# A change to a kernel

A Trainium2 kernel in raw Bass. Each change is traced through the code before it is run; then its result is given, and at the end why.

## The inputs

The reference program's inputs, by name, type and shape:

~~~text
dense_ctx: float32 [1024, 16]
ids: int32 [1024, 32]
tbl_0: float32 [1250, 32]
tbl_1: float32 [12500, 32]
tbl_2: float32 [1250, 32]
tbl_3: float32 [1000, 32]
tbl_4: float32 [1250, 32]
tbl_5: float32 [1000, 32]
tbl_6: float32 [125000, 32]
tbl_7: float32 [125000, 32]
tbl_8: float32 [125000, 32]
tbl_9: float32 [125000, 32]
tbl_10: float32 [1250, 32]
tbl_11: float32 [125000, 32]
tbl_12: float32 [12500, 32]
tbl_13: float32 [12500, 32]
tbl_14: float32 [1250, 32]
tbl_15: float32 [1250, 32]
tbl_16: float32 [1000, 32]
tbl_17: float32 [125000, 32]
tbl_18: float32 [12500, 32]
tbl_19: float32 [125000, 32]
tbl_20: float32 [1000, 32]
tbl_21: float32 [1250, 32]
tbl_22: float32 [12500, 32]
tbl_23: float32 [1250, 32]
tbl_24: float32 [12500, 32]
tbl_25: float32 [1000, 32]
tbl_26: float32 [1250, 32]
tbl_27: float32 [1000, 32]
tbl_28: float32 [1250, 32]
tbl_29: float32 [1000, 32]
tbl_30: float32 [1250, 32]
tbl_31: float32 [1250, 32]
W_top1: float32 [272, 512]
b_top1: float32 [512]
W_top2: float32 [512, 256]
b_top2: float32 [256]
W_top3: float32 [256, 1]
L0_rec_filter_0: float32 [1, 1024, 128]
L0_rec_filter_1: float32 [1, 4096, 128]
~~~

## The kernel

This version passes the check below.

~~~python
from contextlib import ExitStack
import concourse.bass as bass
from concourse import mybir
ALU = mybir.AluOpType
ACT = mybir.ActivationFunctionType
AX = mybir.AxisListType
F32 = mybir.dt.float32
F32R = mybir.dt.float32r
I32 = mybir.dt.int32
P = 128
B = 1024
F = 32
D = 32
N = 128
ND = 16
H1, H2 = 512, 256
TILES = B // P
DC = 4
COLS = DC * P
QS = D // DC
NCH = TILES * QS
XROW = D * P
U0 = 5
NJ = F // 4
NI = N // 32
NZ = 8
NS = 7
NDMA = 16
WHOLE, POOL, DVE = "whole", "GpSimd", "VectorE"
KINDS_0 = (POOL, WHOLE, POOL)
KINDS_1 = (POOL, DVE, POOL, WHOLE)
DVE_LAG, ACT_LAG, LOW_LAG = 9, 5, 2
class Unit:
    def __init__(self, count, layer, ahead, js, i):
        self.layer, self.ahead, self.js, self.i = layer, ahead, js, i
        self.kind = KINDS_0[js[0] // 2] if layer == 0 else KINDS_1[i]
        self.split = self.kind != WHOLE
        self.n, self.s, self.low = count["unit"], count["split"], count[self.kind]
        count["unit"] += 1
        count["split"] += self.split
        count[self.kind] += 1
def section(count, more):
    one = [Unit(count, 1, 0, (0, 1), i) for i in range(NI)]
    if more:
        one += layer_0(count, 1)
    for j in range(2, NJ, 2):
        one += [Unit(count, 1, 0, (j, j + 1), i) for i in range(NI)]
    return one
def layer_0(count, ahead):
    return [Unit(count, 0, ahead, js, 0) for js in ((0, 1), (2, 3), (4,))]
def build(nc, dense_ctx, ids, tables, W_top1, b_top1, W_top2, b_top2, W_top3, filter_0, filter_1, out):
    START = {"unit": 0, "split": 0, WHOLE: 0, POOL: 0, DVE: 0}
    first = layer_0(START, 0)
    PER = {k: 0 for k in START}
    sections = [section(PER, True) for _ in range(QS)]
    ending = {k: 0 for k in START}
    last_sections = [section(ending, q < QS - 1) for q in range(QS)]
    tile_units = [u for sec in sections for u in sec]
    last_units = [u for sec in last_sections for u in sec]
    assert PER["unit"] % NZ == 0 and PER["split"] % NS == 0
    END0 = NI + 2
    HALF1 = NI + 3 + NI - 1
    SEC = len(sections[0])
    def before(t, u, back, splits):
        if u in first:
            return None
        here = last_units if isinstance(t, int) and t == TILES - 1 else tile_units
        if splits:
            here = [v for v in here if v.split]
        k = (u.s if splits else u.n) - back
        if k >= 0:
            return t, here[k]
        if isinstance(t, int) and t == 0:
            early = [v for v in first if v.split or not splits]
            return (None, early[k]) if -k <= len(early) else None
        here = [v for v in tile_units if v.split or not splits]
        return t - 1, here[k]
    def units_by(t, k):
        return k + 1 if t is None else START["unit"] + PER["unit"] * t + k + 1
    def splits_by(t, u):
        return u.s + 1 if t is None else START["split"] + PER["split"] * t + u.s + 1
    def lows_by(t, u):
        return u.low + 1 if t is None else START[u.kind] + PER[u.kind] * t + u.low + 1
    def body_sections(last):
        return last_sections if last else sections
    split0 = [j for j in range(U0) if KINDS_0[j // 2] != WHOLE]
    whole0 = [j for j in range(U0) if KINDS_0[j // 2] == WHOLE]
    split1 = [(j, i) for j in range(NJ) for i in range(NI) if KINDS_1[i] != WHOLE]
    whole1 = [(j, i) for j in range(NJ) for i in range(NI) if KINDS_1[i] == WHOLE]
    whole_at = {(0, j, 0): k for k, j in enumerate(whole0)}
    whole_at.update({(1, j, i): len(whole0) + k for k, (j, i) in enumerate(whole1)})
    split_at = {(0, j, 0): k for k, j in enumerate(split0)}
    split_at.update({(1, j, i): len(split0) + k for k, (j, i) in enumerate(split1)})
    with ExitStack() as ctx:
        def sb(name, shape, dt=F32):
            return ctx.enter_context(nc.sbuf_tensor(name, shape, dt))
        def ps(name, shape):
            return ctx.enter_context(nc.psum_tensor(name, shape, F32))
        def sem(name):
            return ctx.enter_context(nc.semaphore(name))
        x_dram = nc.dram_tensor("x_dram", [TILES, 2 * F, XROW], F32)
        y_dram = nc.dram_tensor("y_dram", [2, N, COLS], F32)
        idx = sb("idx", [P, F], I32)
        rows = sb("rows", [P, F * D])
        xt = sb("xt", [P, 2, COLS])
        xs = [sb(f"xs{p}", [P, NJ, COLS]) for p in range(2)]
        xp = [sb(f"xp{p}", [P, 1, COLS]) for p in range(2)]
        yr = [sb(f"yr{p}", [P, NI, COLS]) for p in range(2)]
        y0 = [sb(f"y0{p}", [P, COLS]) for p in range(2)]
        z = sb("z", [P, NZ, 2, COLS])
        zh = sb("zh", [P, NS, 2, COLS], F32R)
        zl = sb("zl", [P, NS, 2, COLS], F32R)
        w_whole = sb("w_whole", [P, len(whole_at), N])
        wh = sb("wh", [P, len(split_at), N], F32R)
        wl = sb("wl", [P, len(split_at), N], F32R)
        acc0 = sb("acc0", [P, COLS])
        acc1 = sb("acc1", [P, COLS])
        sum0 = sb("sum0", [P, P])
        sum1 = sb("sum1", [P, P])
        dense_t = sb("dense_t", [P, B])
        w1 = sb("w1", [P, 3, H1])
        w2 = sb("w2", [P, H1 // P, H2])
        w3 = sb("w3", [P, H2 // P])
        b1 = sb("b1", [P, H1 // P])
        b2 = sb("b2", [P, H2 // P])
        h1 = sb("h1", [P, H1 // P, P])
        h2 = sb("h2", [P, H2 // P, P])
        ident = sb("ident", [P, P])
        y_out = sb("y_out", [1, P])
        w1_raw = [yr[p][:, :, :].rearrange("p i (j n) -> p i j n", n=N) for p in range(2)]
        w0_raw = xs[1][:, 0:2, :].rearrange("p a (j n) -> p (a j) n", n=N)
        w0_swap = xs[1][:, 2:3, :].rearrange("p a (j n) -> p (a j) n", n=N)
        dense = xp[1][:, 0, 0:P]
        dense_turn = xp[1][:, 0, P:2 * P]
        ps_t = ps("ps_t", [P, 2, COLS])
        ps_0 = [ps(f"ps_0{p}", [P, COLS]) for p in range(2)]
        ps_1 = [ps(f"ps_1{p}", [P, COLS]) for p in range(2)]
        ps_h1 = ps("ps_h1", [P, COLS])
        ps_h2 = ps("ps_h2", [P, COLS])
        ps_y = ps_h2[0:1, H2:H2 + P]
        idx_loaded = sem("idx_loaded")
        gathered = sem("gathered")
        t_filled = sem("t_filled")
        t_copied = sem("t_copied")
        x_written = sem("x_written")
        xs_low = [sem(f"xs_low{p}") for p in range(2)]
        xs_high = [sem(f"xs_high{p}") for p in range(2)]
        xp_loaded = [sem(f"xp_loaded{p}") for p in range(2)]
        yr_loaded = [sem(f"yr_loaded{p}") for p in range(2)]
        y_written = sem("y_written")
        z_made = sem("z_made")
        zh_made = sem("zh_made")
        zl_made = {DVE: sem("zl_dve"), POOL: sem("zl_pool")}
        unit_done = sem("unit_done")
        y0_made = sem("y0_made")
        acc0_made = sem("acc0_made")
        acc1_made = sem("acc1_made")
        sum0_made = sem("sum0_made")
        sum1_made = sem("sum1_made")
        ident_zero = sem("ident_zero")
        ident_made = sem("ident_made")
        w0_zeros = sem("w0_zeros")
        pad_zeros = sem("pad_zeros")
        w0_loaded = sem("w0_loaded")
        w1_loaded = sem("w1_loaded")
        mlp_loaded = sem("mlp_loaded")
        dense_loaded = sem("dense_loaded")
        dense_turned = sem("dense_turned")
        dense_copied = sem("dense_copied")
        dense_ready = sem("dense_ready")
        w0_summed = sem("w0_summed")
        wh_made = sem("wh_made")
        w_ready = sem("w_ready")
        h1_filled = sem("h1_filled")
        h1_made = sem("h1_made")
        h2_filled = sem("h2_filled")
        h2_made = sem("h2_made")
        y_filled = sem("y_filled")
        y_made = sem("y_made")
        out_written = sem("out_written")
        def slot_n(t, u):
            return (u.n if t is None else START["unit"] + u.n) % NZ
        def slot_s(t, u):
            return (u.s if t is None else START["split"] + u.s) % NS
        def filter_loads():
            f0, f1 = filter_0[0], filter_1[0]
            loads0, loads1 = [], []
            for shift in range(F):
                j, s = shift // 4, shift % 4
                for lo, hi, wrap in ((0, F - shift, 0), (F - shift, F, F)):
                    if hi <= lo:
                        continue
                    part, k = slice(32 * s + lo, 32 * s + hi), hi - lo
                    if shift <= 16:
                        r = lo * 33 + shift - wrap
                        loads0.append((w0_raw[part, j, :], f0[r:r + 33 * (k - 1) + 1:33, :]))
                    if 0 < shift < 16:
                        r = lo * 33 + 32 * (shift - wrap)
                        loads0.append((w0_swap[part, j, :], f0[r:r + 33 * (k - 1) + 1:33, :]))
                    r = lo * 129 + 128 * (shift - wrap)
                    src = bass.AP(f1.tensor, f1.offset + r * N, [[129 * N, k], [32 * N, NI], [1, N]])
                    loads1.append((w1_raw[j // 4][part, :, j % 4, :], src))
            return loads0, loads1
        loads0, loads1 = filter_loads()
        block = ctx.enter_context(nc.Block())
        @block.sync
        def _(sp):
            def load_idx(t):
                sp.dma_start(idx[:, :], ids[bass.ds(t * P, P), :]).then_inc(idx_loaded, NDMA)
            def load_xs(t, q, j0, loaded):
                src = x_dram[t, 0:1, q * COLS:(q + 1) * COLS]
                for s in range(4):
                    shifted = bass.AP(src.tensor, src.offset + (4 * j0 + s) * XROW,
                                      [[XROW, F], [4 * XROW, NJ // 2], [1, COLS]])
                    sp.dma_start(xs[q % 2][32 * s:32 * s + 32, j0:j0 + NJ // 2, :], shifted).then_inc(
                        loaded[q % 2], NDMA)
            def load_xp(t, q):
                for s in range(4):
                    sp.dma_start(xp[q % 2][32 * s:32 * s + 32, 0, :],
                                 x_dram[t, 0:F, q * COLS:(q + 1) * COLS]).then_inc(xp_loaded[q % 2], NDMA)
            def load_yr(c, p):
                sp.wait_ge(y_written, NDMA * (c + 1))
                for s in range(4):
                    sp.dma_start(yr[p][32 * s:32 * s + 32, :, :],
                                 y_dram[p].rearrange("(i f) c -> f i c", f=32)).then_inc(yr_loaded[p], NDMA)
            load_idx(0)
            sp.wait_ge(w0_zeros, 1)
            for dst, src in loads0:
                sp.dma_start(dst, src).then_inc(w0_loaded, NDMA)
            sp.wait_ge(x_written, 2 * NDMA)
            load_xp(0, 0)
            load_xs(0, 0, 0, xs_low)
            load_xs(0, 0, NJ // 2, xs_high)
            sp.wait_ge(w_ready, 1)
            sp.wait_ge(dense_ready, TILES * NDMA)
            load_xp(0, 1)
            load_xs(0, 1, 0, xs_low)
            load_xs(0, 1, NJ // 2, xs_high)
            load_yr(0, 0)
            def body(t, zero, last):
                for q in range(QS):
                    c = QS * t + q
                    here = SEC * q
                    more1 = not (last and q == QS - 1)
                    more2 = not (last and q >= QS - 2)
                    if q == 0 and not last:
                        sp.wait_ge(gathered, NDMA * F * (t + 1))
                        load_idx(t + 1)
                    if more1:
                        if not (zero and q == 0):
                            sp.wait_ge(z_made, units_by(t, here - 1))
                            load_xs(t if q < QS - 1 else t + 1, (q + 1) % QS, NJ // 2, xs_high)
                        load_yr(c + 1, (q + 1) % 2)
                    if more2:
                        sp.wait_ge(z_made, units_by(t, here + HALF1))
                        t2 = t if q < QS - 2 else t + 1
                        if q == QS - 2:
                            sp.wait_ge(x_written, 2 * NDMA * (t + 2))
                        load_xp(t2, (q + 2) % QS)
                        load_xs(t2, (q + 2) % QS, 0, xs_low)
            body(0, True, False)
            with sp.Fori(1, TILES - 1) as t:
                body(t, False, False)
            body(TILES - 1, False, True)
            sp.wait_ge(out_written, NDMA * TILES)
        @block.gpsimd
        def _(pool):
            def gather(f):
                nc.gpsimd.indirect_dma_start(
                    out=rows[:, f * D:(f + 1) * D], out_offset=None, in_=tables[f][:, :],
                    in_offset=bass.IndirectOffsetOnAxis(ap=idx[:, f:f + 1], axis=0)).then_inc(gathered, NDMA)
            def low_part(t, u):
                k = len(u.js)
                pool.wait_ge(zh_made, splits_by(t, u))
                old = before(t, u, NS, True)
                if old:
                    pool.wait_ge(unit_done, units_by(old[0], old[1].n))
                nc.gpsimd.tensor_tensor(zl[:, slot_s(t, u), 0:k, :], z[:, slot_n(t, u), 0:k, :],
                                        zh[:, slot_s(t, u), 0:k, :].bitcast(F32),
                                        ALU.subtract).then_inc(zl_made[POOL], 1)
            nc.gpsimd.memset(ident[:, :], 0.0).then_inc(ident_zero, 1)
            pool.wait_ge(ident_zero, 1)
            nc.gpsimd.affine_select(out=ident[:, :], in_=ident[:, :], compare_op=ALU.not_equal, fill=1.0, base=0,
                                    pattern=[[-1, P]], channel_multiplier=1).then_inc(ident_made, 1)
            pool.wait_ge(idx_loaded, NDMA)
            for f in range(F):
                gather(f)
            for u in first:
                if u.kind == POOL:
                    low_part(None, u)
            def body(t, last):
                f = 0
                for q in range(QS):
                    for k, u in enumerate(body_sections(last)[q]):
                        if u.kind != POOL:
                            continue
                        fetch = not last and q < 5 and k >= NI and f < F
                        if fetch and f == 0:
                            pool.wait_ge(idx_loaded, NDMA * (t + 2))
                            pool.wait_ge(t_filled, t + 1)
                        low_part(t, u)
                        if fetch:
                            gather(f)
                            f += 1
                assert last or f == F
            body(0, False)
            with pool.Fori(1, TILES - 1) as t:
                body(t, False)
            body(TILES - 1, True)
        @block.scalar
        def _(act):
            def high_part(t, u):
                k = len(u.js)
                act.wait_ge(z_made, units_by(t, u.n))
                old = before(t, u, NS, True)
                if old:
                    act.wait_ge(unit_done, units_by(old[0], old[1].n))
                nc.scalar.activation(zh[:, slot_s(t, u), 0:k, :], z[:, slot_n(t, u), 0:k, :],
                                     ACT.Copy).then_inc(zh_made, 1)
            def store_x(t):
                act.wait_ge(t_filled, t + 1)
                if not (isinstance(t, int) and t == 0):
                    act.wait_ge(x_written, 2 * NDMA * t)
                for k in range(2):
                    ins = nc.scalar.activation(xt[:, k, :], ps_t[:, k, :], ACT.Copy)
                ins.then_inc(t_copied, 1)
                act.wait_ge(t_copied, t + 1)
                for r in (0, F):
                    act.dma_start(x_dram[t, r:r + F, :].rearrange("f (g c) -> (f g) c", g=4),
                                  xt[:, :, :].rearrange("p a c -> p (a c)")).then_inc(x_written, NDMA)
            def relu_0(t, c, p, u, early):
                if not early:
                    act.wait_ge(acc0_made, c - 1)
                    act.wait_ge(y_written, NDMA * (c - 1))
                act.wait_ge(unit_done, units_by(t, u.n))
                nc.scalar.activation(y0[p][:, :], ps_0[p][:, :], ACT.Relu).then_inc(y0_made, 1)
                act.wait_ge(y0_made, c + 1)
                act.dma_start(y_dram[p], y0[p][:, :]).then_inc(y_written, NDMA)
            def relu_h1(t):
                act.wait_ge(h1_filled, t + 1)
                for m in range(H1 // P):
                    ins = nc.scalar.activation(h1[:, m, :], ps_h1[:, m * P:(m + 1) * P], ACT.Relu, bias=b1[:, m:m + 1])
                ins.then_inc(h1_made, 1)
            def relu_h2(t):
                act.wait_ge(h2_filled, t + 1)
                for m in range(H2 // P):
                    ins = nc.scalar.activation(h2[:, m, :], ps_h2[:, m * P:(m + 1) * P], ACT.Relu, bias=b2[:, m:m + 1])
                ins.then_inc(h2_made, 1)
            def store_y(t):
                if not (isinstance(t, int) and t == 0):
                    act.wait_ge(out_written, NDMA * t)
                act.wait_ge(y_filled, t + 1)
                nc.scalar.activation(y_out[:, :], ps_y, ACT.Copy).then_inc(y_made, 1)
                act.wait_ge(y_made, t + 1)
                act.dma_start(out[bass.ds(t * P, P), :].rearrange("b a -> a b"), y_out[:, :]).then_inc(out_written, NDMA)
            for dst, src in loads1:
                act.dma_start(dst, src).then_inc(w1_loaded, NDMA)
            act.dma_start(dense.rearrange("p (k c) -> p k c", c=ND),
                          dense_ctx.rearrange("(k p) c -> p k c", p=P)).then_inc(dense_loaded, NDMA)
            act.dma_start(w1[:, 0:2, :], W_top1[0:2 * P, :].rearrange("(k p) n -> p k n", p=P)).then_inc(mlp_loaded, NDMA)
            act.dma_start(w2[:, :, :], W_top2.rearrange("(k p) n -> p k n", p=P)).then_inc(mlp_loaded, NDMA)
            act.dma_start(w3[:, :], W_top3.rearrange("(k p) a -> p (k a)", p=P),
                          allow_slow_non_contiguous=True).then_inc(mlp_loaded, NDMA)
            act.dma_start(b1[:, :], b_top1.rearrange("(k p) -> p k", p=P),
                          allow_slow_non_contiguous=True).then_inc(mlp_loaded, NDMA)
            act.dma_start(b2[:, :], b_top2.rearrange("(k p) -> p k", p=P),
                          allow_slow_non_contiguous=True).then_inc(mlp_loaded, NDMA)
            act.wait_ge(pad_zeros, 1)
            act.dma_start(w1[0:ND, 2, :], W_top1[2 * P:2 * P + ND, :]).then_inc(mlp_loaded, NDMA)
            act.wait_ge(dense_turned, 1)
            nc.scalar.activation(dense_turn, ps_t[:, 1, 0:P], ACT.Copy).then_inc(dense_copied, 1)
            act.wait_ge(dense_copied, 1)
            for k in range(TILES):
                act.dma_start(dense_t[0:ND, k * P:(k + 1) * P], dense_turn[ND * k:ND * k + ND, :]).then_inc(
                    dense_ready, NDMA)
            act.wait_ge(w0_summed, 1)
            for j in split0:
                nc.scalar.activation(wh[:, split_at[0, j, 0], :], w0_raw[:, j, :], ACT.Copy).then_inc(wh_made, 1)
            act.wait_ge(w1_loaded, NDMA * len(loads1))
            for j, i in split1:
                nc.scalar.activation(wh[:, split_at[1, j, i], :], w1_raw[j // 4][:, i, j % 4, :],
                                     ACT.Copy).then_inc(wh_made, 1)
            store_x(0)
            for u in first:
                if u.split:
                    high_part(None, u)
            relu_0(None, 0, 0, first[-1], True)
            def body(t, zero, last):
                for q in range(QS):
                    c = QS * t + q
                    for k, u in enumerate(body_sections(last)[q]):
                        if u.split:
                            high_part(t, u)
                        if k == END0 + ACT_LAG and not (last and q == QS - 1):
                            relu_0(t, c + 1, (q + 1) % 2, body_sections(last)[q][END0], zero and q == 0)
                        if q == 5 and k == 3 + ACT_LAG and not last:
                            store_x(t + 1)
                        if not zero:
                            if (q, k) == H1_RELU:
                                relu_h1(t - 1)
                            if (q, k) == H2_RELU:
                                relu_h2(t - 1)
                            if (q, k) == Y_COPY:
                                store_y(t - 1)
            body(0, True, False)
            with act.Fori(1, TILES - 1) as t:
                body(t, False, False)
            body(TILES - 1, False, True)
            relu_h1(TILES - 1)
            relu_h2(TILES - 1)
            store_y(TILES - 1)
        @block.vector
        def _(dve):
            def product(t, u, q):
                k = len(u.js)
                t1 = 0 if t is None else t
                c_mod = q + u.ahead
                p = c_mod % 2
                loads = 4 * NDMA * (QS // 2 * t1 + c_mod // 2 + 1)
                if u.layer == 0 and u.js[0] == 0:
                    dve.wait_ge(xp_loaded[p], loads)
                    dve.wait_ge(xs_low[p], loads)
                if u.layer == 0 and u.js[0] == 4:
                    dve.wait_ge(xs_high[p], loads)
                if u.layer == 1 and u.js[0] == 0 and u.i == 0:
                    dve.wait_ge(yr_loaded[p], loads)
                old = before(t, u, NZ, False)
                if old:
                    if old[1].split:
                        dve.wait_ge(zl_made[old[1].kind], lows_by(*old))
                    else:
                        dve.wait_ge(unit_done, units_by(old[0], old[1].n))
                other = xp[p][:, 0:1, :] if u.layer == 0 else yr[p][:, u.i:u.i + 1, :]
                nc.vector.tensor_tensor(z[:, slot_n(t, u), 0:k, :], xs[p][:, u.js[0]:u.js[0] + k, :],
                                        other.broadcast_to((P, k, COLS)), ALU.mult).then_inc(z_made, 1)
            def low_part(t, u):
                k = len(u.js)
                dve.wait_ge(zh_made, splits_by(t, u))
                old = before(t, u, NS, True)
                if old:
                    dve.wait_ge(unit_done, units_by(old[0], old[1].n))
                nc.vector.tensor_tensor(zl[:, slot_s(t, u), 0:k, :], z[:, slot_n(t, u), 0:k, :],
                                        zh[:, slot_s(t, u), 0:k, :].bitcast(F32),
                                        ALU.subtract).then_inc(zl_made[DVE], 1)
            def add_0(c, p, starts):
                dve.wait_ge(y0_made, c + 1)
                if starts:
                    nc.vector.tensor_copy(acc0[:, :], y0[p][:, :]).then_inc(acc0_made, 1)
                else:
                    dve.wait_ge(acc0_made, c)
                    nc.vector.tensor_tensor(acc0[:, :], acc0[:, :], y0[p][:, :], ALU.add).then_inc(acc0_made, 1)
            def add_1(t, c, p, end, starts):
                dve.wait_ge(unit_done, units_by(t, end))
                if starts:
                    nc.vector.tensor_scalar(acc1[:, :], ps_1[p][:, :], 0.0, None, ALU.max).then_inc(acc1_made, 1)
                else:
                    dve.wait_ge(acc1_made, c)
                    nc.vector.scalar_tensor_tensor(out=acc1[:, :], in0=ps_1[p][:, :], scalar=0.0, in1=acc1[:, :],
                                                   op0=ALU.max, op1=ALU.add).then_inc(acc1_made, 1)
            def finish_sum(t, acc, acc_made, total, total_made):
                dve.wait_ge(acc_made, QS * (t + 1))
                if not (isinstance(t, int) and t == 0):
                    dve.wait_ge(h1_filled, t)
                nc.vector.tensor_reduce(total[:, :], acc[:, :].rearrange("p (e b) -> p b e", b=P), AX.X,
                                        ALU.add).then_inc(total_made, 1)
            nc.vector.memset(w0_raw[:, U0 - 1, :], 0.0)
            nc.vector.memset(w0_swap[:, 0, :], 0.0).then_inc(w0_zeros, 1)
            nc.vector.memset(w1[:, 2, :], 0.0)
            nc.vector.memset(dense_t[:, :], 0.0).then_inc(pad_zeros, 1)
            dve.wait_ge(w0_loaded, NDMA * len(loads0))
            nc.vector.tensor_tensor(w0_raw[:, 0:4, :], w0_raw[:, 0:4, :], w0_swap[:, 0:4, :],
                                    ALU.add).then_inc(w0_summed, 1)
            dve.wait_ge(w0_summed, 1)
            for j in whole0:
                nc.vector.tensor_copy(w_whole[:, whole_at[0, j, 0], :], w0_raw[:, j, :])
            for j in split0:
                k = split_at[0, j, 0]
                dve.wait_ge(wh_made, k + 1)
                nc.vector.tensor_tensor(wl[:, k, :], w0_raw[:, j, :], wh[:, k, :].bitcast(F32), ALU.subtract)
            dve.wait_ge(w1_loaded, NDMA * len(loads1))
            for j, i in whole1:
                nc.vector.tensor_copy(w_whole[:, whole_at[1, j, i], :], w1_raw[j // 4][:, i, j % 4, :])
            for j, i in split1:
                k = split_at[1, j, i]
                dve.wait_ge(wh_made, k + 1)
                ins = nc.vector.tensor_tensor(wl[:, k, :], w1_raw[j // 4][:, i, j % 4, :],
                                              wh[:, k, :].bitcast(F32), ALU.subtract)
            ins.then_inc(w_ready, 1)
            for u in first:
                product(None, u, 0)
            add_0(0, 0, True)
            def body(t, zero, last):
                waiting = []
                for q in range(QS):
                    c = QS * t + q
                    for k, u in enumerate(body_sections(last)[q]):
                        product(t, u, q)
                        while waiting and u.n - waiting[0].n >= LOW_LAG:
                            low_part(t, waiting.pop(0))
                        if u.kind == DVE:
                            waiting.append(u)
                        if k == DVE_LAG and not (zero and q == 0):
                            add_1(t, c - 1, (q + 1) % 2, SEC * q - 1, q == 1)
                            if q == 0:
                                finish_sum(t - 1, acc1, acc1_made, sum1, sum1_made)
                        if k == END0 + DVE_LAG and not (last and q == QS - 1):
                            add_0(c + 1, (q + 1) % 2, q == QS - 1)
                            if q == QS - 2:
                                finish_sum(t, acc0, acc0_made, sum0, sum0_made)
                while waiting:
                    low_part(t, waiting.pop(0))
            body(0, True, False)
            with dve.Fori(1, TILES - 1) as t:
                body(t, False, False)
            body(TILES - 1, False, True)
            add_1(TILES - 1, NCH - 1, 1, len(last_units) - 1, False)
            finish_sum(TILES - 1, acc1, acc1_made, sum1, sum1_made)
        @block.tensor
        def _(pe):
            def transpose_x(t):
                pe.wait_ge(gathered, NDMA * F * (t + 1))
                if not (isinstance(t, int) and t == 0):
                    pe.wait_ge(t_copied, t)
                for e in range(8):
                    ins = nc.tensor.matmul(ps_t[:, e // 4, e % 4 * P:(e % 4 + 1) * P], rows[:, e:F * D:8],
                                           ident[:, :], start=True, stop=True, is_transpose=True)
                ins.then_inc(t_filled, 1)
            def unit(t, u, q):
                c = (0 if t is None else QS * t) + q + u.ahead
                p = (q + u.ahead) % 2
                at = ps_0[p] if u.layer == 0 else ps_1[p]
                begins = u.js[0] == 0 and u.i == 0
                ends = u.js[-1] == U0 - 1 if u.layer == 0 else (u.js[-1] == NJ - 1 and u.i == NI - 1)
                early = (t is None or (isinstance(t, int) and t == 0)) and q + u.ahead < 2
                if begins and not early:
                    pe.wait_ge(y0_made if u.layer == 0 else acc1_made, c - 1)
                if not u.split:
                    pe.wait_ge(z_made, units_by(t, u.n))
                    for k, j in enumerate(u.js):
                        ins = nc.tensor.matmul(at[:, :], w_whole[:, whole_at[u.layer, j, u.i], :],
                                               z[:, slot_n(t, u), k, :],
                                               start=begins and k == 0, stop=ends and j == u.js[-1])
                else:
                    r = slot_s(t, u)
                    pe.wait_ge(zh_made, splits_by(t, u))
                    for k, j in enumerate(u.js):
                        w = split_at[u.layer, j, u.i]
                        nc.tensor.matmul(at[:, :], wh[:, w, :], zh[:, r, k, :], start=begins and k == 0, stop=False)
                        nc.tensor.matmul(at[:, :], wl[:, w, :], zh[:, r, k, :], start=False, stop=False)
                    pe.wait_ge(zl_made[u.kind], lows_by(t, u))
                    for k, j in enumerate(u.js):
                        w = split_at[u.layer, j, u.i]
                        ins = nc.tensor.matmul(at[:, :], wh[:, w, :], zl[:, r, k, :], start=False,
                                               stop=ends and j == u.js[-1])
                ins.then_inc(unit_done, 1)
            def perceptron_1(t):
                pe.wait_ge(sum0_made, t + 1)
                pe.wait_ge(sum1_made, t + 1)
                for m in range(H1 // P):
                    for k, x in ((0, sum0[:, :]), (1, sum1[:, :]), (2, dense_t[:, bass.ds(t * P, P)])):
                        ins = nc.tensor.matmul(ps_h1[:, m * P:(m + 1) * P], w1[:, k, m * P:(m + 1) * P], x,
                                               start=k == 0, stop=k == 2)
                ins.then_inc(h1_filled, 1)
            def perceptron_2(t):
                pe.wait_ge(h1_made, t + 1)
                for m in range(H2 // P):
                    for k in range(H1 // P):
                        ins = nc.tensor.matmul(ps_h2[:, m * P:(m + 1) * P], w2[:, k, m * P:(m + 1) * P], h1[:, k, :],
                                               start=k == 0, stop=k == H1 // P - 1)
                ins.then_inc(h2_filled, 1)
            def perceptron_3(t):
                pe.wait_ge(h2_made, t + 1)
                for k in range(H2 // P):
                    ins = nc.tensor.matmul(ps_y, w3[:, k:k + 1], h2[:, k, :], start=k == 0, stop=k == H2 // P - 1)
                ins.then_inc(y_filled, 1)
            pe.wait_ge(ident_made, 1)
            pe.wait_ge(dense_loaded, NDMA)
            nc.tensor.matmul(ps_t[:, 1, 0:P], dense, ident[:, :], start=True, stop=True,
                             is_transpose=True).then_inc(dense_turned, 1)
            pe.wait_ge(dense_copied, 1)
            transpose_x(0)
            pe.wait_ge(w_ready, 1)
            for u in first:
                unit(None, u, 0)
            def body(t, zero, last):
                if not zero:
                    pass
                for q in range(QS):
                    for k, u in enumerate(body_sections(last)[q]):
                        unit(t, u, q)
                        if q == 5 and k == 3 and not last:
                            transpose_x(t + 1)
                        if not zero:
                            if (q, k) == H1_MM:
                                perceptron_1(t - 1)
                            if (q, k) == H2_MM:
                                perceptron_2(t - 1)
                            if (q, k) == Y_MM:
                                perceptron_3(t - 1)
            body(0, True, False)
            pe.wait_ge(mlp_loaded, 6 * NDMA)
            pe.wait_ge(dense_ready, TILES * NDMA)
            with pe.Fori(1, TILES - 1) as t:
                body(t, False, False)
            body(TILES - 1, False, True)
            perceptron_1(TILES - 1)
            perceptron_2(TILES - 1)
            perceptron_3(TILES - 1)
H1_MM, H1_RELU = (0, 14), (1, 1)
H2_MM, H2_RELU = (1, 8), (1, 14)
Y_MM, Y_COPY = (2, 2), (2, 8)
_TABLES = [f"tbl_{f}" for f in range(F)]
_INS = (["dense_ctx", "ids"] + _TABLES
        + ["W_top1", "b_top1", "W_top2", "b_top2", "W_top3", "L0_rec_filter_0", "L0_rec_filter_1"])
def kernel(**inputs):
    import numpy as np
    from concourse import bacc
    from concourse.bass_utils import run_bass_kernel_spmd
    nc = bacc.Bacc("TRN2", target_bir_lowering=False, num_devices=1)
    arrays, aps = {}, {}
    for name in _INS:
        a = np.ascontiguousarray(inputs[name])
        arrays[f"in_{name}"] = a
        aps[name] = nc.dram_tensor(f"in_{name}", a.shape, mybir.dt.from_np(a.dtype), kind="ExternalInput").ap()
    out = nc.dram_tensor("out_y", (B, 1), F32, kind="ExternalOutput").ap()
    build(nc, aps["dense_ctx"], aps["ids"], [aps[k] for k in _TABLES], aps["W_top1"], aps["b_top1"],
          aps["W_top2"], aps["b_top2"], aps["W_top3"], aps["L0_rec_filter_0"], aps["L0_rec_filter_1"], out)
    r = run_bass_kernel_spmd(nc, [arrays], core_ids=[0])
    return r.results[0]["out_y"]
~~~

## The check

Each version is built for the chip and then run in the instruction-level simulator with its race detector on. The run must end, and the outputs must be finite and agree with the reference within bounds. A version can fail by a data race, a semaphore race, a deadlock, NaN or inf, wrong values, a read of memory that it has not written, or a refusal by the build. The simulator fills memory that was never written with NaN and refuses most reads of bytes that still belong to an earlier tile.

## Change 1, to the kernel above

~~~diff
--- before.py
+++ after.py
@@ -30,6 +30,7 @@
 KINDS_0 = (POOL, WHOLE, POOL)
 KINDS_1 = (POOL, DVE, POOL, WHOLE)
 DVE_LAG, ACT_LAG, LOW_LAG = 9, 5, 2
+EARLY = 12
 class Unit:
     def __init__(self, count, layer, ahead, js, i):
         self.layer, self.ahead, self.js, self.i = layer, ahead, js, i
@@ -100,6 +101,9 @@
             return ctx.enter_context(nc.semaphore(name))
         x_dram = nc.dram_tensor("x_dram", [TILES, 2 * F, XROW], F32)
         y_dram = nc.dram_tensor("y_dram", [2, N, COLS], F32)
+        f0_m = nc.dram_tensor("f0_m", [F, 2 * F, N], F32)
+        f0_h = nc.dram_tensor("f0_h", [2 * F, F, N], F32)
+        f1_h = nc.dram_tensor("f1_h", [2 * F, N, N], F32)
         idx = sb("idx", [P, F], I32)
         rows = sb("rows", [P, F * D])
         xt = sb("xt", [P, 2, COLS])
@@ -161,6 +165,8 @@
         ident_made = sem("ident_made")
         w0_zeros = sem("w0_zeros")
         pad_zeros = sem("pad_zeros")
+        f0_doubled = sem("f0_doubled")
+        f1_doubled = sem("f1_doubled")
         w0_loaded = sem("w0_loaded")
         w1_loaded = sem("w1_loaded")
         mlp_loaded = sem("mlp_loaded")
@@ -182,26 +188,19 @@
             return (u.n if t is None else START["unit"] + u.n) % NZ
         def slot_s(t, u):
             return (u.s if t is None else START["split"] + u.s) % NS
-        def filter_loads():
-            f0, f1 = filter_0[0], filter_1[0]
-            loads0, loads1 = [], []
-            for shift in range(F):
-                j, s = shift // 4, shift % 4
-                for lo, hi, wrap in ((0, F - shift, 0), (F - shift, F, F)):
-                    if hi <= lo:
-                        continue
-                    part, k = slice(32 * s + lo, 32 * s + hi), hi - lo
-                    if shift <= 16:
-                        r = lo * 33 + shift - wrap
-                        loads0.append((w0_raw[part, j, :], f0[r:r + 33 * (k - 1) + 1:33, :]))
-                    if 0 < shift < 16:
-                        r = lo * 33 + 32 * (shift - wrap)
-                        loads0.append((w0_swap[part, j, :], f0[r:r + 33 * (k - 1) + 1:33, :]))
-                    r = lo * 129 + 128 * (shift - wrap)
-                    src = bass.AP(f1.tensor, f1.offset + r * N, [[129 * N, k], [32 * N, NI], [1, N]])
-                    loads1.append((w1_raw[j // 4][part, :, j % 4, :], src))
-            return loads0, loads1
-        loads0, loads1 = filter_loads()
+        def w0_load(s):
+            src = f0_m[0:1, 0, :]
+            rows_hm = bass.AP(src.tensor, src.offset + s * N, [[(2 * F + 1) * N, F], [4 * N, U0 if s == 0 else 4], [1, N]])
+            src = f0_h[0:1, 0, :]
+            j0 = 1 if s == 0 else 0
+            rows_mh = bass.AP(src.tensor, src.offset + (4 * j0 + s) * F * N, [[(F + 1) * N, F], [4 * F * N, 4 - j0], [1, N]])
+            part = slice(32 * s, 32 * s + 32)
+            return (w0_raw[part, 0:(U0 if s == 0 else 4), :], rows_hm), (w0_swap[part, j0:4, :], rows_mh)
+        def w1_load(s, half, i):
+            src = f1_h[0:1, 0, :]
+            of = bass.AP(src.tensor, src.offset + ((16 * half + s) * N + 32 * i) * N,
+                         [[(N + 1) * N, F], [4 * N * N, 4], [1, N]])
+            return w1_raw[half][32 * s:32 * s + 32, i, :, :], of
         block = ctx.enter_context(nc.Block())
         @block.sync
         def _(sp):
@@ -224,9 +223,15 @@
                     sp.dma_start(yr[p][32 * s:32 * s + 32, :, :],
                                  y_dram[p].rearrange("(i f) c -> f i c", f=32)).then_inc(yr_loaded[p], NDMA)
             load_idx(0)
+            f0 = filter_0[0].rearrange("(h m) n -> h m n", m=F)
+            for r in (0, F):
+                sp.dma_start(f0_m[:, r:r + F, :], f0).then_inc(f0_doubled, NDMA)
+                sp.dma_start(f0_h[r:r + F, :, :], f0).then_inc(f0_doubled, NDMA)
             sp.wait_ge(w0_zeros, 1)
-            for dst, src in loads0:
-                sp.dma_start(dst, src).then_inc(w0_loaded, NDMA)
+            sp.wait_ge(f0_doubled, 4 * NDMA)
+            for s in range(4):
+                for dst, src in w0_load(s):
+                    sp.dma_start(dst, src).then_inc(w0_loaded, NDMA)
             sp.wait_ge(x_written, 2 * NDMA)
             load_xp(0, 0)
             load_xs(0, 0, 0, xs_low)
@@ -237,20 +242,22 @@
             load_xs(0, 1, 0, xs_low)
             load_xs(0, 1, NJ // 2, xs_high)
             load_yr(0, 0)
-            def body(t, zero, last):
+            sp.wait_ge(gathered, NDMA * F)
+            load_idx(1)
+            def body(t, zero, ahead, last):
                 for q in range(QS):
                     c = QS * t + q
                     here = SEC * q
                     more1 = not (last and q == QS - 1)
                     more2 = not (last and q >= QS - 2)
-                    if q == 0 and not last:
-                        sp.wait_ge(gathered, NDMA * F * (t + 1))
-                        load_idx(t + 1)
                     if more1:
                         if not (zero and q == 0):
                             sp.wait_ge(z_made, units_by(t, here - 1))
                             load_xs(t if q < QS - 1 else t + 1, (q + 1) % QS, NJ // 2, xs_high)
                         load_yr(c + 1, (q + 1) % 2)
+                    if q == 5 and ahead:
+                        sp.wait_ge(gathered, NDMA * F * (t + 2))
+                        load_idx(t + 2)
                     if more2:
                         sp.wait_ge(z_made, units_by(t, here + HALF1))
                         t2 = t if q < QS - 2 else t + 1
@@ -258,10 +265,11 @@
                             sp.wait_ge(x_written, 2 * NDMA * (t + 2))
                         load_xp(t2, (q + 2) % QS)
                         load_xs(t2, (q + 2) % QS, 0, xs_low)
-            body(0, True, False)
-            with sp.Fori(1, TILES - 1) as t:
-                body(t, False, False)
-            body(TILES - 1, False, True)
+            body(0, True, True, False)
+            with sp.Fori(1, TILES - 2) as t:
+                body(t, False, True, False)
+            body(TILES - 2, False, False, False)
+            body(TILES - 1, False, False, True)
             sp.wait_ge(out_written, NDMA * TILES)
         @block.gpsimd
         def _(pool):
@@ -288,25 +296,32 @@
             for u in first:
                 if u.kind == POOL:
                     low_part(None, u)
-            def body(t, last):
-                f = 0
+            def body(t, zero, ahead, last):
+                f = 0 if zero else EARLY
                 for q in range(QS):
-                    for k, u in enumerate(body_sections(last)[q]):
+                    if q == 5:
+                        assert last or f == F
+                        f = 0
+                    low = 0
+                    for u in body_sections(last)[q]:
                         if u.kind != POOL:
                             continue
-                        fetch = not last and q < 5 and k >= NI and f < F
+                        tile = 1 if q < 5 else 2
+                        fetch = (not last if q < 5 else ahead) and f < (F if q < 5 else EARLY)
+                        fetch = fetch and low in ((2, 3, 4, 5, 6, 7, 8) if zero and q < 5 else (2, 4, 7, 9))
                         if fetch and f == 0:
-                            pool.wait_ge(idx_loaded, NDMA * (t + 2))
-                            pool.wait_ge(t_filled, t + 1)
+                            pool.wait_ge(idx_loaded, NDMA * (t + tile + 1))
+                            pool.wait_ge(t_filled, t + tile)
                         low_part(t, u)
                         if fetch:
                             gather(f)
                             f += 1
-                assert last or f == F
-            body(0, False)
-            with pool.Fori(1, TILES - 1) as t:
-                body(t, False)
-            body(TILES - 1, True)
+                        low += 1
+            body(0, True, True, False)
+            with pool.Fori(1, TILES - 2) as t:
+                body(t, False, True, False)
+            body(TILES - 2, False, False, False)
+            body(TILES - 1, False, False, True)
         @block.scalar
         def _(act):
             def high_part(t, u):
@@ -353,8 +368,9 @@
                 nc.scalar.activation(y_out[:, :], ps_y, ACT.Copy).then_inc(y_made, 1)
                 act.wait_ge(y_made, t + 1)
                 act.dma_start(out[bass.ds(t * P, P), :].rearrange("b a -> a b"), y_out[:, :]).then_inc(out_written, NDMA)
-            for dst, src in loads1:
-                act.dma_start(dst, src).then_inc(w1_loaded, NDMA)
+            f1 = filter_1[0].rearrange("(h m) n -> h m n", m=N)
+            for r in (0, F):
+                act.dma_start(f1_h[r:r + F, :, :], f1).then_inc(f1_doubled, NDMA)
             act.dma_start(dense.rearrange("p (k c) -> p k c", c=ND),
                           dense_ctx.rearrange("(k p) c -> p k c", p=P)).then_inc(dense_loaded, NDMA)
             act.dma_start(w1[:, 0:2, :], W_top1[0:2 * P, :].rearrange("(k p) n -> p k n", p=P)).then_inc(mlp_loaded, NDMA)
@@ -365,6 +381,12 @@
                           allow_slow_non_contiguous=True).then_inc(mlp_loaded, NDMA)
             act.dma_start(b2[:, :], b_top2.rearrange("(k p) -> p k", p=P),
                           allow_slow_non_contiguous=True).then_inc(mlp_loaded, NDMA)
+            act.wait_ge(f1_doubled, 2 * NDMA)
+            for half in range(2):
+                for s in range(4):
+                    for i in range(NI):
+                        dst, src = w1_load(s, half, i)
+                        act.dma_start(dst, src).then_inc(w1_loaded, NDMA)
             act.wait_ge(pad_zeros, 1)
             act.dma_start(w1[0:ND, 2, :], W_top1[2 * P:2 * P + ND, :]).then_inc(mlp_loaded, NDMA)
             act.wait_ge(dense_turned, 1)
@@ -376,7 +398,7 @@
             act.wait_ge(w0_summed, 1)
             for j in split0:
                 nc.scalar.activation(wh[:, split_at[0, j, 0], :], w0_raw[:, j, :], ACT.Copy).then_inc(wh_made, 1)
-            act.wait_ge(w1_loaded, NDMA * len(loads1))
+            act.wait_ge(w1_loaded, 8 * NI * NDMA)
             for j, i in split1:
                 nc.scalar.activation(wh[:, split_at[1, j, i], :], w1_raw[j // 4][:, i, j % 4, :],
                                      ACT.Copy).then_inc(wh_made, 1)
@@ -467,7 +489,7 @@
             nc.vector.memset(w0_swap[:, 0, :], 0.0).then_inc(w0_zeros, 1)
             nc.vector.memset(w1[:, 2, :], 0.0)
             nc.vector.memset(dense_t[:, :], 0.0).then_inc(pad_zeros, 1)
-            dve.wait_ge(w0_loaded, NDMA * len(loads0))
+            dve.wait_ge(w0_loaded, 8 * NDMA)
             nc.vector.tensor_tensor(w0_raw[:, 0:4, :], w0_raw[:, 0:4, :], w0_swap[:, 0:4, :],
                                     ALU.add).then_inc(w0_summed, 1)
             dve.wait_ge(w0_summed, 1)
@@ -477,7 +499,7 @@
                 k = split_at[0, j, 0]
                 dve.wait_ge(wh_made, k + 1)
                 nc.vector.tensor_tensor(wl[:, k, :], w0_raw[:, j, :], wh[:, k, :].bitcast(F32), ALU.subtract)
-            dve.wait_ge(w1_loaded, NDMA * len(loads1))
+            dve.wait_ge(w1_loaded, 8 * NI * NDMA)
             for j, i in whole1:
                 nc.vector.tensor_copy(w_whole[:, whole_at[1, j, i], :], w1_raw[j // 4][:, i, j % 4, :])
             for j, i in split1:
~~~

### Trace

1. The hunks in the diff's order.
 - `EARLY = 12`: a Python constant.
 - `f0_m` [32,64,128], `f0_h` [64,32,128], `f1_h` [64,128,128]: new DRAM tensors.
 - Semaphores `f0_doubled`, `f1_doubled` are added.
 - `filter_loads` is replaced by `w0_load` and `w1_load`, touching `w0_raw`, `w0_swap`, `w1_raw`.
 - SP: four doubling DMAs, a wait, eight loads. `load_idx(1)` moves to the prelude, later `load_idx(t + 2)` to q == 5. The loop is split into 0, 1..5, 6, 7.
 - GpSimd: gathers are spread over q < 5 and q >= 5, with new `idx_loaded` and `t_filled` waits and the same split loop.
 - ACT: two doubling DMAs, then 32 `w1_load` DMAs moved later; the `w1_loaded` wait changes.
 - DVE: the constants of the `w0_loaded` and `w1_loaded` waits change.

2. Do the `w0_load` addresses reproduce the old ones? `f0_m[:, r:r + F, :]` for r = 0, 32 gives f0_m[h, m] = f0[h, m mod 32]. `rows_hm` for partition h and block j reads column h + s + 4j of row h, which is shift 4j+s. The old code read row `lo * 33 + shift - wrap`, the same element. The largest column is 31 + 16 = 47, below 64. For s = 0 five blocks are loaded, otherwise four, so shift <= 16 as before. `rows_mh` reads row h + shift, column h of `f0_h`, with shift 0 left out by `j0 = 1`. The block that is not loaded stays zero by `nc.vector.memset(w0_swap[:, 0, :], 0.0)`, and block 4 for s > 0 by the memset of `w0_raw[:, U0 - 1, :]`. Values agree.

3. Does `w1_load` agree? Source offset is ((16·half + s + 4jj + p)·128 + 32i + p)·128. The old one was row (p + shift), column p + 32i, with shift = 4(4·half + jj) + s. Equal. The largest row is 31 + 31 = 62 < 64. The destination `w1_raw[half][32 * s:32 * s + 32, i, :, :]` is [32,4,128], as is the source, with partitions from dim 0 alone.

4. Who writes the doubled tensors before they are read? SP waits `f0_doubled, 4 * NDMA` after exactly four DMAs; ACT waits `f1_doubled, 2 * NDMA` after exactly two. The Trainium skill's DMA page says that only the full increment means all data has landed; each wait takes the sum of every DMA on its semaphore, so no partial count meets it. `w0_loaded`: 4 x 2 = 8 DMAs against `8 * NDMA`. `w1_loaded`: 2·4·4 = 32 against `8 * NI * NDMA` = 32·16. All match.

5. Can the moved ACT loads block anything? ACT waits only for its own two DMAs, then `pad_zeros`, which DVE raises before its first wait. `dense_loaded` is issued before the new wait, so PE gets its operand. `yr` is first reloaded after SP's `w_ready` wait, which follows all reads of `w1_raw`. This closes.

6. Do the gather counts add up? A section is k0..k3 (layer 1, i = 0..3), k4, k5, k6 (layer 0: POOL, WHOLE, POOL), then twelve layer 1 units. Pool units are low 0 = k0, low 1 = k2, low 2 = k4, low 3 = k6, low 4..9 in the rest. Tile 0, q < 5: seven positions per section, 35 >= 32, so f reaches 32. q = 5..7: four each, 12 = EARLY. Middle tiles: 12 + 5·4 = 32. Tile 6: the same 32, then none. The assert at q == 5 holds, and `load_idx` covers tiles 0, 1, then 2..7 from t = 0..5.

7. Is `idx` overwritten too early? `load_idx(1)` follows `sp.wait_ge(gathered, NDMA * F)`, and `load_idx(t + 2)` follows `gathered >= NDMA * F * (t + 2)`. At that point all tile t + 1 gathers have been issued by the end of q = 4 and none of tile t + 2 can start, since Pool waits `idx_loaded`. The write is ordered after the reads. `rows` is likewise guarded by `t_filled, t + tile`.

8. Can Pool start tile 1's gathers in tile 0, q = 0? At low 2 it waits `idx_loaded` >= 32 and `t_filled` >= 1. SP issues `load_idx(1)` after `load_yr(0, 0)`, which needs `y_written` >= 16. That comes from `relu_0(None, 0, 0, first[-1], True)`, on units of `first`, whose Pool low parts precede the body. No loop of waits here.

9. The same question at q = 5, t = 0. Pool reaches k = 4 with low == 2, q >= 5, `ahead` true, f == 0. Before `low_part(t, u)` it executes `pool.wait_ge(idx_loaded, NDMA * (t + tile + 1))` with tile = 2, so 48, and `t_filled` >= 2. Only loads 0 and 1 have been issued (32). The third is `load_idx(t + 2)` at SP's q == 5.

10. What does SP wait for before that line? At q = 5, `more1` is true, so `load_yr(c + 1, ...)` comes first, with c + 1 = 6: `sp.wait_ge(y_written, NDMA * (c + 1))` with the parameter 6, hence 7·16 = 112. One y store per chunk: chunk 0 gives 16, the section q store gives chunk q + 1. After section 4 the count is 96. The seventh store is `relu_0(t, c + 1, ...)` of section 5, which waits `unit_done` up to unit END0 = 6 of section 5.

11. What does that unit need? PE executes units in order. Section 5's k = 4 is a POOL split unit and PE waits `zl_made[u.kind], lows_by(t, u)` for it, an increment made only by Pool's `low_part` for k = 4. Pool is standing before exactly that `low_part`. So: Pool waits for `load_idx(2)`; SP must first pass `y_written` >= 112; ACT's store needs PE's k = 4; PE needs Pool. Each engine's stream runs in program order, and no other instruction raises any of these.

12. Could the `t_filled` half or the `gathered` wait hide a way out? `t_filled` >= 2 is raised by the transpose after k == 3 of section 5, which is independent of k = 4, so that one is met. `gathered` >= 1024 is met too, since all 32 gathers were issued by q = 4. Neither lifts the `idx_loaded` wait. Does any other SP line load the indices earlier? The old q == 0 `load_idx(t + 1)`, which stood before `load_yr`, has been removed. The cycle stands.

13. Weighing: the weight loads, counts, bounds and overwrite guards all close. The single fault is the cycle at tile 0, section 5, met on every schedule because each wait is unconditional. Nothing earlier is refused by the build as far as the lines show: the new DMAs have plain operands and matching shapes. The forecast is that SP, Pool, PE and ACT stop in tile 0 with `idx_loaded` at 32 and `y_written` at 96, and DVE soon after.

Verdict before the run: it deadlocks (chance of passing: 3 in 100).

### Result

The version deadlocked.

~~~text
DeadlockException: Deadlock detected!
simulate(): machine quiescent with 44 timeline(s) still parked — deadlock:
  core 0 I-1391: parked on SemWait { wait: SyncWait { sync_type: semaphore, id: 100, ant_name: Some("idx_loaded"), wait_mode: sem_ge_imm, wait_value: Some(48), wait_reg: None }, receive_overhead_ns: 8 }
  core 0 I-197: parked on SemWait { wait: SyncWait { sync_type: semaphore, id: 113, ant_name: Some("y_written"), wait_mode: sem_ge_imm, wait_value: Some(112), wait_reg: None }, receive_overhead_ns: 0 }
  core 0 I-3093: parked on SemWait { wait: SyncWait { sync_type: semaphore, id: 118, ant_name: Some("unit_done"), wait_mode: sem_ge_imm, wait_value: Some(105), wait_reg: None }, receive_overhead_ns: 8 }
  core 0 I-4726: parked on SemWait { wait: SyncWait { sync_type: semaphore, id: 117, ant_name: Some("zl_pool"), wait_mode: sem_ge_imm, wait_value: Some(55), wait_reg: None }, receive_overhead_ns: 7 }
  core 0 I-7041: parked on SemWait { wait: SyncWait { sync_type: semaphore, id: 117, ant_name: Some("zl_pool"), wait_mode: sem_ge_imm, wait_value: Some(55), wait_reg: None }, receive_overhead_ns: 29 }
[cut]
~~~

## Trying a fix

Steps 9 to 11 found this cycle: `idx_loaded` at 48 is Pool's wait, `y_written` at 112 is SP's, `unit_done` at 105 is ACT's, and `zl_pool` at 55 needs Pool. SP must issue `load_idx(t + 2)` before section 5's `load_yr`; its `gathered` guard must stay.

~~~diff
--- before.py
+++ after.py
@@ -251,4 +251,7 @@
                     more1 = not (last and q == QS - 1)
                     more2 = not (last and q >= QS - 2)
+                    if q == 5 and ahead:
+                        sp.wait_ge(gathered, NDMA * F * (t + 2))
+                        load_idx(t + 2)
                     if more1:
                         if not (zero and q == 0):
@@ -256,7 +259,4 @@
                             load_xs(t if q < QS - 1 else t + 1, (q + 1) % QS, NJ // 2, xs_high)
                         load_yr(c + 1, (q + 1) % 2)
-                    if q == 5 and ahead:
-                        sp.wait_ge(gathered, NDMA * F * (t + 2))
-                        load_idx(t + 2)
                     if more2:
                         sp.wait_ge(z_made, units_by(t, here + HALF1))
~~~

The index load now waits only for gathers issued by the end of section 4, whose inputs SP loaded before section 5. `t_filled` comes after k3, ahead of the blocked k4, so Pool can continue. The `gathered` wait still protects `idx`, and every count is unchanged. The new risk is that this wait delays section 5's high load and `load_yr`, but section 4 needs neither. A later fault hidden by the deadlock remains possible. Chance of passing: 90 in 100.

The patched version passed the check.

The run confirms that the cycle is gone and that no race or wrong value shows in the simulator; the patched version was not run on a chip. The patch cures the fault by moving one block, and keeps the change. In exchange, section 5's `load_xs` and `load_yr` now stand behind the `gathered` wait. By the code, a place directly before `load_yr`, after `load_xs`, would also serve; that was not tested.

## Why change 1 failed

The rule is that an engine's waits run in program order, so a load must not stand behind a wait that needs work its consumer does only after that load. It follows from the code's own waits. The first kernel kept it by issuing `load_idx(t + 1)` before `load_yr` in section 0.

A chip would hang too (not run): the code's waits cannot be met, and the Trainium skill's page on hangs names unsatisfiable semaphore waits as a usual cause.

The trace in hindsight. The forecast was right, and steps 9 to 11 decided it. Step 13's values of 32 and 96 follow from the code. The result bears out step 12: no other line loads the indices earlier. The patched version keeps the same weight loads and gather schedule, so the closings of steps 2 to 8 agree with its pass in the simulator.

To carry over. When a prefetch is moved to another place in one engine's program, list the waits that now stand before it on that engine, and check that none needs work that the engine awaiting the prefetch issues only after its own wait.
